# A change to a kernel

A Trainium2 kernel in raw Bass. Each change is traced through the code before it is run; then its result is given, and at the end why.

## The inputs

From the reference program:

~~~python
kernel_name = 'mk_adj_resnorm_d2_adj_r2_2f964a'
~~~

The reference program's inputs, by name, type and shape:

~~~text
x: float32 [4096, 128]
adj: float32 [4096, 4096]
L0_gnn_gat_W: float32 [3, 128, 128]
L0_gnn_gat_a: float32 [3, 256, 1]
L0_gnn_edge_Wih: float32 [384, 128]
L0_gnn_edge_Whh: float32 [384, 128]
L0_gnn_edge_bih: float32 [384]
L0_gnn_edge_bhh: float32 [384]
L0_gnn_node_Wih: float32 [384, 128]
L0_gnn_node_Whh: float32 [384, 128]
L0_gnn_node_bih: float32 [384]
L0_gnn_node_bhh: float32 [384]
L1_gnn_W_proj: float32 [128, 128]
L1_gnn_b_proj: float32 [128]
L1_gnn_W_gcn: float32 [128, 128]
L1_gnn_b_gcn: float32 [128]
~~~

## The kernel

This version passes the check below. Parts that the changes do not touch are left out, as marked.

~~~python
import math
from contextlib import ExitStack
import concourse.bass as bass
from concourse import mybir
ALU = mybir.AluOpType
ACT = mybir.ActivationFunctionType
AX_X = mybir.AxisListType.X
F32 = mybir.dt.float32
F32R = mybir.dt.float32r
BF16 = mybir.dt.bfloat16
I32 = mybir.dt.int32
P = 128
N = 4096
H = 128
HEADS = 3
NB = N // P
CHUNK = 4
CW = CHUNK * P
NCHUNK = NB // CHUNK
GRP = 8
NGRP = NB // GRP
QUARTER = N // 4
PIECE = 4
PW = PIECE * CW
NPIECE = NB // PIECE
NPIECES = NCHUNK * NPIECE
RING = 5
ALPHA = 0.2
NEG_INF = -9000000000000000.0
TOPK = 350
EPS = 1e-5
NPART = 3
NUV = 2 * HEADS
NST = 1 + NPART * NUV
ROWS = 32
LEVELS = 14
NLEV = HEADS * LEVELS
SPAN = 112.0
TOP = 57.0
SCORE_MAX = 65536.0
TINY = 1e-30
F8 = mybir.dt.float8e4
NE = 1 + HEADS
LOWEST = -3.0e38
KINDS = ("edge", "node")
SCRATCH = {
    "e_signed": (NUV, N),
    "ns_t": (P, N),
    "r_den": (HEADS, N),
    "y_t": (NB, P, HEADS * P),
    "adj_top_t": (NB, P, N),
    "shifts": (NCHUNK, 2 * HEADS * CHUNK, P),
}
class Mem:
    def __init__(self, nc, ctx, tag=""):
        self.nc, self.ctx, self.tag = nc, ctx, tag
    def sb(self, name, shape, dt=F32):
        return self.ctx.enter_context(self.nc.sbuf_tensor(self.tag + name, shape, dt))
    def ps(self, name, shape, dt=F32):
        return self.ctx.enter_context(self.nc.psum_tensor(self.tag + name, shape, dt))
def piece_of(n):
    c, g = divmod(n, NPIECE)
    return c, (g + {0: 1, NCHUNK - 1: NCHUNK - 1}.get(c, 0)) % NPIECE
def load_piece(engine, dram, pieces, loaded, n):
    c, g = piece_of(n)
    engine.dma_start(pieces[:, n % RING, :, :], dram["adj_c"][c, :, g * PIECE:(g + 1) * PIECE, :]).then_inc(loaded[n % RING], 16)
def loads_of(n):
    return 16 * (n // RING + (1 if n % RING else 0))
def wait_piece(engine, loaded, cleared, n):
    c, g = piece_of(n)
    if g == c:
        engine.wait_ge(cleared, CHUNK * (c + 1))
    else:
        engine.wait_ge(loaded[n % RING], loads_of(n))
# ... lines 75 to 80 stand in the diff
    def view(dims, dt=F32):
        nonlocal at
        n = math.prod(dims.values()) // (2 if dt == BF16 else 1)
        words, at = flat[:, 0, at:at + n], at + n
        names = list(dims)
        return (words if dt == F32 else words.bitcast(dt)).rearrange(f"p ({' '.join(names)}) -> p {' '.join(names)}", **dims)
    tables = {n: view({"t": NB, "h": HEADS}) for n in ("lev", "ref", "dist", "value")}
    tables["value_parts"] = view({"s": NPART, "t": NB, "h": HEADS}, BF16)
    tables["one_hot"] = view({"t": NB, "h": HEADS, "l": LEVELS}, BF16)
    tables["table"], tables["base"] = view({"h": HEADS, "l": LEVELS}), view({"h": HEADS})
    tables["minus_e"] = view({"t": NB, "h": NE})
    tables["top_col"], tables["back_col"] = view({"a": 1}), view({"a": 1})
    tables["parts"] = flat[:, RING - 1, 0:NPART * NB * NLEV // 2].bitcast(BF16).rearrange("p (t s h l) -> p t s h l", s=NPART, h=HEADS, l=LEVELS)
    return tables
def last_ns_in(ring):
    c = NCHUNK - 1
    return ring[:, SUMS_SLOT + c // PIECE, c % PIECE, :]
def support_phase(nc, sem, dram, keep):
    w_ready, x_t_ready, const_ready = sem("a_w"), sem("a_x_t"), sem("a_const")
    x_ready = [sem(f"a_x{s}") for s in range(RING)]
    exps, parts_made, small = sem("a_exps"), sem("a_parts"), sem("a_small")
    loaded = [sem(f"a_loaded{s}") for s in range(RING)]
    first_loaded = [sem(f"a_first_loaded{j}") for j in range(PIECE)]
    folded, folded_out, uv_done, uv_out, split = (sem("a_" + n) for n in ("folded", "folded_out", "uv_done", "uv_out", "split"))
    filled, cleared, masked, signed, ns_done, ns_out, pos_done, prod_out = (
        sem("a_" + n) for n in ("filled", "cleared", "masked", "signed", "ns_done", "ns_out", "pos_done", "prod_out"))
    e_sum, e_step, e_made, e_turned, ranged = (sem("a_" + n) for n in ("e_sum", "e_step", "e_made", "e_turned", "ranged"))
    flag_step, totals, topped, top_set, e_kept = (sem("a_" + n) for n in ("flag_step", "totals", "topped", "top_set", "e_kept"))
    uv_t_done, uv_t_out = sem("a_uv_t_done"), sem("a_uv_t_out")
    ns_stored = keep["ns_stored"]
    with ExitStack() as ctx:
        m = Mem(nc, ctx)
        pieces, x_t, last_ns = keep["ring"], keep["flat"][:, ES_AT:ES_AT + N], last_ns_in(keep["ring"])
        w_t = m.sb("w_t", [P, HEADS, H])
        a_sb = m.sb("a_sb", [P, HEADS, 2])
        w6 = m.sb("w6", [P, ROWS])
        uv = m.sb("uv", [P, NB, NUV])
        score, limits = m.sb("score", [P, NE]), m.sb("limits", [NE, 3])
        signs = m.sb("signs", [P, PW], F8)
        below_zero = m.sb("below_zero", [P, NPIECES])
        below = m.sb("below", [P, 1])
        prod_sb = [m.sb(f"prod_sb{b}", [P, CW]) for b in range(2)]
        ns_sb = [m.sb(f"ns_sb{b}", [P, CW]) for b in range(2)]
        e_scl = m.sb("e_scl", [NE, CW])
        e_sb = [m.sb(f"e_sb{b}", [NE, CW]) for b in range(2)]
        tops, lows = m.sb("tops", [NE, NCHUNK]), m.sb("lows", [NE, NCHUNK])
        found, held = m.sb("found", [NE, 3]), m.sb("held", [NE, 3])
        low, all_held = m.sb("low", [NE, 1]), m.sb("all_held", [NE, 1])
        top_diag, wide_ones = m.sb("top_diag", [NE, NE]), m.sb("wide_ones", [NE, P])
        safe = m.sb("safe", [1, 2])
        ns_ps = [m.ps(f"ns_ps{b}", [P, CW]) for b in range(2)]
        pos_ps = [m.ps(f"pos_ps{b}", [P, CW]) for b in range(2)]
        e_ps, e_t_ps, uv_ps, end_ps = (m.ps(n, [P, CW]) for n in ("e_ps", "e_t_ps", "uv_ps", "end_ps"))
        w6_ps = end_ps[:, 0:NUV]
        uv_turned = [t[:, :].rearrange("p (r q j) -> p r q j", q=CHUNK, j=ROWS) for t in (uv_ps, end_ps)]
        x_sb, uv_parts, ident, off_diag, ones, mask = (keep[k] for k in ("x_sb", "uv_parts", "ident", "off_diag", "ones", "mask"))
        e_cols, levels = keep["e_cols"], keep["levels"]
        table, base, top_col, back_col, lev, ref, dist, value, value_parts, one_hot, parts, minus_e = (
            keep["tables"][k] for k in ("table", "base", "top_col", "back_col", "lev", "ref", "dist", "value", "value_parts", "one_hot",
                                        "parts", "minus_e"))
        offsets, index = levels[:, 0:NLEV].rearrange("p (h l) -> p h l", h=HEADS), levels[:, 2 * NLEV:2 * NLEV + LEVELS]
        part = [uv_parts[:, :, 1 + k * NUV:1 + (k + 1) * NUV] for k in range(NPART)]
        block = ctx.enter_context(nc.Block())
        @block.sync
        def _(sp):
            for n in range(NPIECE):
                tiles = slice((n + 1) % NPIECE * PIECE, ((n + 1) % NPIECE + 1) * PIECE)
                if n >= RING:
# ... lines 149 to 155 stand in the diff
                    for j in range(PIECE):
                        sp.dma_start(pieces[:, 0, j, :], dram["adj_c"][0, :, PIECE + j, :]).then_inc(first_loaded[j], 16)
                if n == UV_AFTER:
                    sp.dma_start(x_t, dram["x_t"]).then_inc(x_t_ready, 16)
            for n in range(NPIECE, NPIECES):
                sp.wait_ge(masked, n - RING + 1)
                sp.wait_ge(signed, n - RING + 1)
                sp.wait_ge(ns_done, n - RING + 1)
                load_piece(sp, dram, pieces, loaded, n)
        @block.gpsimd
        def _(pool):
            pool.wait_ge(const_ready, 80)
            for n in range(NPIECES):
                c, g = piece_of(n)
                if g != c:
                    continue
                pool.wait_ge(loaded[n % RING], loads_of(n))
                for r in range(CHUNK):
                    one = pieces[:, n % RING, r, r * P:(r + 1) * P]
                    nc.gpsimd.tensor_tensor(one, one, off_diag[:, :], ALU.mult).then_inc(cleared, 1)
        @block.scalar
        def _(act):
            def count_below(n):
                if n:
                    wait_piece(act, loaded, cleared, n)
                if n:
                    act.wait_ge(signed, n)
                nc.scalar.activation(signs[:, :], pieces[:, n % RING, :, :].rearrange("p k n -> p (k n)"), ACT.Relu, scale=-1.0, saturate=False,
                                     accum_out=below_zero[:, n:n + 1]).then_inc(signed, 1)
            def ns_take_out(c):
                b, out = c % 2, ns_sb[c % 2][:, :] if c < NCHUNK - 1 else last_ns
                act.wait_ge(ns_done, NPIECE * (c + 1))
                if c == NCHUNK - 1:
                    act.wait_ge(masked, NPIECES)
                    act.wait_ge(signed, NPIECES)
                elif c >= 2:
                    act.wait_ge(ns_stored[b], 16 * (c // 2))
                nc.scalar.copy(out, ns_ps[b][:, :]).then_inc(ns_out, 1)
                act.wait_ge(ns_out, c + 1)
                act.dma_start(dram["ns_t"][:, c * CW:(c + 1) * CW], out).then_inc(ns_stored[b], 16)
            def pos_take_out(c):
                act.wait_ge(pos_done, c + 1)
# ... lines 198 to 203 stand in the diff
            act.dma_start(w_t[:, :, :], dram["gat_W_t"].rearrange("h g f -> g h f")).then_inc(w_ready, 16)
            act.dma_start(a_sb[:, :, :], dram["gat_a"]).then_inc(w_ready, 16)
            act.dma_start(ident[:, :], dram["ident"]).then_inc(const_ready, 16)
            act.dma_start(score[:, :], dram["score"]).then_inc(const_ready, 16)
            act.dma_start(limits[:, :], dram["limits"]).then_inc(const_ready, 16)
            act.dma_start(keep["levels"][:, :], dram["levels"]).then_inc(const_ready, 16)
            for n in range(NPIECES):
                count_below(n)
                c, g = divmod(n, NPIECE)
                if c and g == 0:
                    ns_take_out(c - 1)
                if c and g == 2:
                    pos_take_out(c - 1)
            pos_take_out(NCHUNK - 1)
            act.wait_ge(small, 11)
            nc.scalar.activation(value[:, :, :], dist[:, :, :], ACT.Exp, bias=top_col[:, :]).then_inc(exps, 1)
            act.wait_ge(e_kept, 2)
            nc.scalar.mul(minus_e[:, :, :], keep["e_cols"][:, :, :], -1.0).then_inc(exps, 1)
            act.wait_ge(ns_stored[0], 16 * (NCHUNK // 2))
            act.wait_ge(ns_stored[1], 16 * (NCHUNK // 2 - 1))
            ns_take_out(NCHUNK - 1)
        @block.vector
        def _(dve):
            nc.vector.memset(ones[:, :], 1.0).then_inc(filled, 1)
            nc.vector.memset(wide_ones[:, :], 1.0).then_inc(filled, 1)
            nc.vector.memset(uv_parts[:, :, :], 0.0).then_inc(filled, 1)
            nc.vector.memset(w6[:, :], 0.0).then_inc(folded_out, 1)
            dve.wait_ge(filled, 3)
            nc.vector.memset(uv_parts[:, :, 0:1], 1.0).then_inc(filled, 1)
            def make_mask(n):
                c, g = piece_of(n)
                if n:
                    wait_piece(dve, loaded, cleared, n)
                else:
                    for j in range(PIECE):
                        dve.wait_ge(first_loaded[j], 16)
                nc.vector.tensor_scalar(mask[:, c, g * PIECE:(g + 1) * PIECE, :], pieces[:, n % RING, :, :], 0.0, None, ALU.is_gt, saturate=False
                                        ).then_inc(masked, 1)
            def cut(tiles):
                n = tiles.stop - tiles.start
                nc.vector.tensor_tensor(one_hot[:, tiles, :, :], lev[:, tiles, :].unsqueeze(3).broadcast_to([P, n, HEADS, LEVELS]),
                                        index.unsqueeze(1).unsqueeze(1).broadcast_to([P, n, HEADS, LEVELS]), ALU.is_equal
                                        ).then_inc(parts_made, 1)
            def make_e(c):
                e = e_sb[c % 2]
                dve.wait_ge(e_sum, c + 1)
                if c:
                    dve.wait_ge(e_made, c)
                nc.vector.tensor_scalar(e_scl[:, :], e_ps[0:NE, :], ALPHA, None, ALU.mult).then_inc(e_step, 1)
                dve.wait_ge(e_step, c + 1)
                if c >= 2:
                    dve.wait_ge(e_turned, c - 1)
                    dve.wait_ge(ranged, 2 * (c - 1))
                nc.vector.tensor_tensor(e[:, :], e_ps[0:NE, :], e_scl[:, :], ALU.max).then_inc(e_made, 1)
                dve.wait_ge(e_made, c + 1)
                nc.vector.tensor_reduce(tops[:, c:c + 1], e[:, :], AX_X, ALU.max).then_inc(ranged, 1)
                nc.vector.tensor_reduce(lows[:, c:c + 1], e[:, :], AX_X, ALU.min).then_inc(ranged, 1)
            for n in range(MASKS_FIRST):
                make_mask(n)
                if n == UV_AFTER - 2:
                    dve.wait_ge(folded, 1)
                    dve.wait_ge(folded_out, 1)
                    nc.vector.tensor_copy(w6[:, 0:NUV], w6_ps).then_inc(folded_out, 1)
                if n == UV_AFTER:
                    dve.wait_ge(uv_t_done, 1)
                    for b in range(2):
                        nc.vector.tensor_copy(prod_sb[b][:, :], pos_ps[b][:, :]).then_inc(uv_t_out, 1)
            dve.wait_ge(uv_done, 1)
            for b in range(2):
                tiles = uv[:, b * NB // 2:(b + 1) * NB // 2, :].rearrange("p (q r) j -> p r q j", r=CHUNK)
                nc.vector.tensor_copy(tiles, uv_turned[b][:, :, :, 0:NUV]).then_inc(uv_out, 1)
            dve.wait_ge(uv_out, 2)
            dve.wait_ge(filled, 4)
            for k in range(NPART):
                nc.vector.tensor_copy(part[k], uv[:, :, :]).then_inc(split, 1)
                dve.wait_ge(split, 2 * k + 1)
                if k < NPART - 1:
                    nc.vector.tensor_tensor(uv[:, :, :], uv[:, :, :], part[k], ALU.subtract).then_inc(split, 1)
                    dve.wait_ge(split, 2 * k + 2)
            for n in range(MASKS_FIRST, NPIECES):
# ... lines 284 to 311 left out
            top = keep["e_max"][:, 1:NE].unsqueeze(1).broadcast_to([P, NB, HEADS])
            nc.vector.tensor_tensor(table[:, :, :], offsets, keep["e_max"][:, 1:NE].unsqueeze(2).broadcast_to([P, HEADS, LEVELS]), ALU.add
                                    ).then_inc(small, 1)
            nc.vector.tensor_scalar(base[:, :], keep["e_max"][:, 1:NE], TOP - SPAN * (LEVELS + 0.5), None, ALU.add).then_inc(small, 1)
            nc.vector.memset(top_col[:, :], TOP).then_inc(small, 1)
            nc.vector.memset(back_col[:, :], MARGIN - TOP).then_inc(small, 1)
            nc.vector.tensor_tensor(dist[:, :, :], top, e, ALU.subtract).then_inc(small, 1)
            dve.wait_ge(small, 5)
            nc.vector.tensor_scalar(lev[:, :, :], dist[:, :, :], 1.0 / SPAN, -0.5, ALU.mult, ALU.add).then_inc(small, 1)
            dve.wait_ge(small, 6)
            nc.vector.tensor_scalar(lev[:, :, :], lev[:, :, :], ROUND, None, ALU.add).then_inc(small, 1)
            dve.wait_ge(small, 7)
            nc.vector.tensor_scalar(lev[:, :, :], lev[:, :, :], -ROUND, 0.0, ALU.add, ALU.max).then_inc(small, 1)
            dve.wait_ge(small, 8)
            nc.vector.tensor_scalar(ref[:, :, :], lev[:, :, :], -SPAN, TOP - 0.5 * SPAN, ALU.mult, ALU.add).then_inc(small, 1)
            dve.wait_ge(small, 9)
            nc.vector.tensor_tensor(ref[:, :, :], ref[:, :, :], top, ALU.add).then_inc(small, 1)
            dve.wait_ge(small, 10)
            nc.vector.tensor_tensor(dist[:, :, :], e, ref[:, :, :], ALU.subtract).then_inc(small, 1)
            halves = [slice(0, NB // 2), slice(NB // 2, NB)]
            cut(halves[0])
            cut(halves[1])
            dve.wait_ge(exps, 1)
            for s in range(NPART):
                nc.vector.tensor_copy(value_parts[:, s, :, :], value[:, :, :]).then_inc(small, 1)
                dve.wait_ge(small, 12 + 2 * s)
                if s < NPART - 1:
                    nc.vector.tensor_tensor(value[:, :, :], value[:, :, :], value_parts[:, s, :, :], ALU.subtract).then_inc(small, 1)
                    dve.wait_ge(small, 13 + 2 * s)
            dve.wait_ge(parts_made, 2)
            for tiles in halves:
                n = tiles.stop - tiles.start
                for s in range(NPART):
                    nc.vector.tensor_tensor(parts[:, tiles, s, :, :], one_hot[:, tiles, :, :],
                                            value_parts[:, s, tiles, :].unsqueeze(3).broadcast_to([P, n, HEADS, LEVELS]), ALU.mult
                                            ).then_inc(parts_made, 1)
            dve.wait_ge(totals, 1)
            nc.vector.tensor_scalar(safe[:, 0:1], uv_ps[0:1, 0:1], 0.0, None, ALU.is_le).then_inc(flag_step, 1)
            nc.vector.tensor_scalar(safe[:, 1:2], uv_ps[0:1, 1:2], 3.0 * NE, None, ALU.is_ge).then_inc(flag_step, 1)
            dve.wait_ge(flag_step, 9)
            nc.vector.tensor_tensor(keep["flags"][0:1, 0:1], safe[:, 0:1], safe[:, 1:2], ALU.mult)
            nc.vector.tensor_copy(keep["flags"][0:1, 1:2], held[0:1, 1:2])
        @block.tensor
        def _(pe):
            def ns_products(n, first=0, end=PIECE):
                c, g = piece_of(n)
                at = n % NPIECE
                if at == 0 and first == 0 and c >= 2:
                    pe.wait_ge(ns_out, c - 1)
                if n:
                    wait_piece(pe, loaded, cleared, n)
                for j in range(first, end):
                    if n == 0:
                        pe.wait_ge(first_loaded[j], 16)
                    mm = nc.tensor.matmul(ns_ps[c % 2][:, :], x_sb[:, g * PIECE + j, :], pieces[:, n % RING, j, :], start=at == 0 and j == 0,
                                          stop=at == NPIECE - 1 and j == PIECE - 1)
                if end == PIECE:
                    mm.then_inc(ns_done, 1)
            def pos_products(c, first=0, end=NPIECE):
                pe.wait_ge(masked, NPIECE * c + end)
                if c == 0:
                    pe.wait_ge(split, 2 * NPART - 1)
                if c >= 2:
                    pe.wait_ge(prod_out, c - 1)
                for i in range(first * PIECE, end * PIECE):
                    q, k = i % CHUNK, piece_of(NPIECE * c + i // PIECE)[1] * PIECE + i % PIECE
                    mm = nc.tensor.matmul(pos_ps[c % 2][q * ROWS:(q + 1) * ROWS, :], uv_parts[:, k, :], mask[:, c, k, :],
                                          start=i < CHUNK, stop=i >= NB - CHUNK)
                if end == NPIECE:
                    mm.then_inc(pos_done, 1)
            def sum_e(c):
                pe.wait_ge(prod_out, c + 1)
                if c:
                    pe.wait_ge(e_made, c)
                else:
                    pe.wait_ge(const_ready, 80)
                nc.tensor.matmul(e_ps[0:NE, :], score[:, :], prod_sb[c % 2][:, :], start=True, stop=True).then_inc(e_sum, 1)
            def turn_e(c):
                pe.wait_ge(e_made, c + 1)
                for r in range(CHUNK):
# ... lines 392 to 399 stand in the diff
                    for h in range(HEADS):
                        last = nc.tensor.matmul(w6_ps[:, 2 * h:2 * h + 2], w_t[:, h, :], a_sb[:, h, :], start=True, stop=True)
                    last.then_inc(folded, 1)
            pe.wait_ge(folded_out, 2)
            pe.wait_ge(x_t_ready, 16)
            for c in range(NCHUNK):
                q = c % CHUNK
                last = nc.tensor.matmul(pos_ps[c // CHUNK][q * ROWS:(q + 1) * ROWS, :], w6[:, :], x_t[:, c * CW:(c + 1) * CW], start=True, stop=True)
            last.then_inc(uv_t_done, 1)
            for n in range(UV_AFTER + 1, NPIECE + 1):
                ns_products(n)
            pe.wait_ge(uv_t_out, 2)
            pe.wait_ge(const_ready, 80)
            for b in range(2):
                for r in range(CHUNK):
                    last = nc.tensor.transpose((uv_ps, end_ps)[b][:, r * P:(r + 1) * P], prod_sb[b][:, r * P:(r + 1) * P], ident[:, :])
            last.then_inc(uv_done, 1)
            end = NCHUNK - 1
            for c in range(1, NCHUNK):
                for g in range(NPIECE if c < end else LAST_EARLY):
                    if c > 1 or g:
                        ns_products(NPIECE * c + g)
                    if g == (1 if c > 1 else 2):
                        pos_products(c - 1)
                    if g == (3 if c < end else 2):
                        sum_e(c - 1)
                    if g == 6:
                        turn_e(c - 1)
            pos_products(end, 0, NPIECE - 1)
            turn_e(end - 1)
            at = NPIECE * end + LAST_EARLY
            ns_products(at, 0, 1)
            pos_products(end, NPIECE - 1)
            ns_products(at, 1, 2)
            sum_e(end)
            ns_products(at, 2)
            turn_e(end)
            ns_products(at + 1, 0, 1)
            pe.wait_ge(filled, 4)
            pe.wait_ge(top_set, 1)
            nc.tensor.matmul(end_ps[:, NE:2 * NE], wide_ones[:, :], top_diag[:, :], start=True, stop=True).then_inc(topped, 1)
            ns_products(at + 1, 1)
            ns_products(at + 2)
            pe.wait_ge(flag_step, 7)
            nc.tensor.matmul(uv_ps[0:1, 1:2], all_held[:, :], ones[0:NE, :], start=True, stop=True)
            nc.tensor.matmul(uv_ps[0:1, 0:1], below[:, :], ones[:, :], start=True, stop=True).then_inc(totals, 1)
            ns_products(NPIECE * end + LAST_EARLY + 3)
def signed_scores_phase(nc, sem, dram, keep):
    loaded = [sem("m_loaded0"), sem("m_loaded1")]
    cleared, masked, mask_free = sem("m_cleared"), sem("m_masked"), sem("m_mask_free")
    products_out = sem("m_products_out")
    e_sum, e_step, e_out = sem("m_e_sum"), sem("m_e_step"), sem("m_e_out")
    sel_loaded = sem("m_sel_loaded")
    e_stored = [sem("m_e_stored0"), sem("m_e_stored1")]
    with ExitStack() as ctx:
        m = Mem(nc, ctx)
        a_t = [m.sb(f"m_a_t{b}", [P, CHUNK, N]) for b in range(2)]
        pos = [m.sb(f"m_pos{b}", [P, CHUNK, GRP * P], BF16) for b in range(2)]
        neg = [m.sb(f"m_neg{b}", [P, CHUNK, GRP * P], BF16) for b in range(2)]
        prod_sb = [m.sb(f"m_prod_sb{b}", [P, 2, CW]) for b in range(2)]
        e_scl = m.sb("m_e_scl", [NUV, CW])
        e_sb = [m.sb(f"m_e_sb{b}", [NUV, CW]) for b in range(2)]
        pos_ps = [m.ps(f"m_pos_ps{b}", [P, CW]) for b in range(2)]
        neg_ps = [m.ps(f"m_neg_ps{b}", [P, CW]) for b in range(2)]
        e_ps = m.ps("m_e_ps", [P, CW])
        sel = m.sb("sel", [P, 2, NUV])
        uv_parts, off_diag = keep["uv_parts"], keep["off_diag"]
        block = ctx.enter_context(nc.Block())
        @block.sync
        def _(sp):
            def load(b, c):
                for r in range(CHUNK):
                    sp.dma_start(a_t[b][:, r, :],
                                 dram["adj_t"][bass.ds(c * CHUNK + r, 1), :, :].rearrange("a p n -> p (a n)")
                                 ).then_inc(loaded[b], 16)
            sp.wait_ge(keep["ns_stored"][1], 16 * (NCHUNK // 2))
            sp.dma_start(sel[:, :, :], dram["sel"]).then_inc(sel_loaded, 16)
            for b in range(2):
                load(b, b)
            with sp.Fori(0, NCHUNK // 2 - 1) as i:
# ... lines 480 to 491 left out
        def _(dve):
# ... lines 493 to 495 left out
            with dve.Fori(0, NCHUNK // 2) as i:
                for b in range(2):
# ... lines 498 to 505 left out
                    nc.vector.tensor_scalar(e_scl[:, :], e_ps[0:NUV, :], ALPHA, None, ALU.mult).then_inc(e_step, 1)
                    dve.wait_ge(e_step, c + 1)
                    dve.wait_ge(e_stored[b], 16 * (i + 1))
                    nc.vector.tensor_tensor(e_sb[b][:, :], e_ps[0:NUV, :], e_scl[:, :], ALU.max).then_inc(e_out, 1)
        @block.tensor
        def _(pe):
            pe.sem_inc(mask_free, 2)
            pe.wait_ge(sel_loaded, 16)
            with pe.Fori(0, NCHUNK // 2) as i:
                for b in range(2):
                    c = 2 * i + b
                    pe.wait_ge(products_out, 2 * (c + 1))
                    for g in range(NGRP):
                        pe.wait_ge(masked, NGRP * c + g + 1)
                        for j in range(GRP):
                            k = g * GRP + j
                            cols = slice(j * P, (j + 1) * P)
                            first, last = k == 0, k == NB - 1
                            nc.tensor.matmul(pos_ps[b][0:NST, :].rearrange("p (r n) -> p r n", n=P), uv_parts[:, k, 0:NST],
                                             pos[g % 2][:, :, cols], start=first, stop=last)
                            mm = nc.tensor.matmul(neg_ps[b][0:NST, :].rearrange("p (r n) -> p r n", n=P), uv_parts[:, k, 0:NST],
# ... lines 527 to 530 left out
                    nc.tensor.matmul(e_ps[0:NUV, :], sel[:, 0, :], prod_sb[b][:, 0, :], start=True, stop=False)
                    nc.tensor.matmul(e_ps[0:NUV, :], sel[:, 1, :], prod_sb[b][:, 1, :], start=False, stop=True
# ... lines 533 to 560 left out
    before = (b - 1) % parities
    return u + NUNIT - max(v for v in range(NUNIT) if slot_of(v, before) == slot_of(u, b))
def signed_attention_phase(nc, sem, dram, keep):
# ... lines 564 to 575 left out
    with ExitStack() as ctx:
# ... lines 577 to 593 left out
        x_sb, ident, den = keep["x_sb"], keep["ident"], keep["den"]
# ... lines 595 to 624 left out
        def _(act):
# ... lines 626 to 628 left out
            def make_bias(t, b, more=True):
                for k in range(4):
                    piece = slice(k * QUARTER, (k + 1) * QUARTER)
# ... lines 632 to 718 left out
        def _(pe):
# ... lines 720 to 729 left out
            def products(t, b, y, u):
                pe.wait_ge(scaled, NUNIT * t + u + 1 + ahead)
                for j in range(UNIT):
                    k = UNIT * u + j
                    mm = nc.tensor.matmul(y_ps[y][:, 0:HEADS * P], x_sb[:, k, :], s_t[u % S_SLOTS][:, j, :],
# ... lines 735 to 793 left out
def tail_programs(nc, sem, dram, keep, banks, m):
# ... lines 795 to 806 left out
    ring, flat, ident, diag, es, x1 = (keep[k] for k in ("ring", "flat", "ident", "diag", "es", "x_sb"))
# ... lines 808 to 814 left out
    buf = {name: ring[:, BUFFER_SLOTS[i // PIECE], i % PIECE, :] for i, name in enumerate(BUFFERS)}
# ... lines 816 to 829 left out
    def rows(c):
        return slice(c * CHUNK, (c + 1) * CHUNK)
    def part_rows(i):
        c, q, end = END_PARTS[i]
        return slice(c * CHUNK + q, c * CHUNK + end)
# ... lines 835 to 874 left out
    def sync_tail(sp):
        def load_unit(u):
            c, g = divmod(u, NPIECE)
            sp.dma_start(piece(u).rearrange("p (k n) -> p k n", n=CW), dram["adj_c"][c, :, g * PIECE:(g + 1) * PIECE, :]
# ... lines 879 to 995 left out
    def vector_tail(dve):
# ... lines 997 to 1039 left out
        def add_x1(i):
            tiles, (c, q, end) = part_rows(i), END_PARTS[i]
            dve.wait_ge(turned2, i + 1)
            nc.vector.tensor_tensor(x1[:, tiles, :], back_ps[i % 2][:, q * P:end * P].rearrange("p (r f) -> p r f", f=H), x1[:, tiles, :], ALU.add
                                    ).then_inc(y2_done, 1)
            dve.wait_ge(y2_done, i + 1)
            center(i, x1[:, tiles, :], mean2[:, tiles], centered2)
        def finish_y(i):
            tiles = part_rows(i)
            dve.wait_ge(squared2, tiles.stop)
            if i < ROOT_ON_ACT:
                t, v, out, at = newton2[:, tiles], var2[:, tiles], root2[:, tiles], ROOT_STEPS * i
                nc.vector.tensor_scalar(t, square_sums2[:, tiles], 1.0 / H, EPS, ALU.mult, ALU.add).then_inc(rooted2, 1)
                nc.vector.tensor_scalar(v, square_sums2[:, tiles], -0.5 / H, -0.5 * EPS, ALU.mult, ALU.add).then_inc(rooted2, 1)
# ... lines 1054 to 1063 left out
            else:
                nc.vector.tensor_scalar(var2[:, tiles], square_sums2[:, tiles], 1.0 / H, EPS, ALU.mult, ALU.add).then_inc(var_made, 1)
                dve.wait_ge(end_root, 2 * (i - ROOT_ON_ACT) + 1)
                nc.vector.reciprocal(root2[:, tiles], root2[:, tiles]).then_inc(end_root, 1)
                dve.wait_ge(end_root, 2 * (i - ROOT_ON_ACT) + 2)
            nc.vector.tensor_tensor(x1[:, tiles, :], x1[:, tiles, :], root2[:, tiles].unsqueeze(2).broadcast_to([P, tiles.stop - tiles.start, H]),
# ... lines 1070 to 1105 left out
    def tensor_tail(pe, combine, es_out):
# ... lines 1107 to 1146 left out
        def graph(u, i, q=0, end=CHUNK, tiles=range(PIECE)):
# ... lines 1148 to 1156 left out
            for j in tiles:
                k = g * PIECE + j
                mm = nc.tensor.matmul(f_ps[i % len(f_ps)][:, q * P:end * P], g_all[:, k, :], piece(u)[:, j * CW + q * P:j * CW + end * P],
                                      start=k == 0, stop=k == NB - 1)
            if tiles.stop == PIECE:
# ... lines 1162 to 1205 left out
        graph(5, 0, tiles=range(0, 2))
        project(end)
        graph(5, 0, tiles=range(2, PIECE))
# ... lines 1209 to 1227 left out
def middle_phase(nc, sem, dram, keep):
# ... lines 1229 to 1237 left out
    with ExitStack() as ctx:
        m = Mem(nc, ctx)
        mask, e_cols, e_max, ident, levels = (keep[k] for k in ("mask", "e_cols", "e_max", "ident", "levels"))
        x_sb, off_diag, es, ones = (keep[k] for k in ("x_sb", "off_diag", "es", "ones"))
        gat_w = m.sb("t_gat_w", [P, HEADS, H])
        table, base, back_col, parts, minus_e = (keep["tables"][k] for k in ("table", "base", "back_col", "parts", "minus_e"))
        sums_sb = [keep["ring"][0:NPART * NLEV, SUMS_SLOT + c // PIECE, c % PIECE, :] for c in range(NCHUNK)]
# ... lines 1245 to 1274 left out
        def _(sp):
# ... lines 1276 to 1282 left out
            for n in range(NPIECES):
# ... lines 1284 to 1286 left out
                if n >= A_RING:
                    sp.wait_ge(terms, PIECE * (n - A_RING + 1))
                else:
                    sp.wait_ge(sums_done, freed(piece_at(n), PW))
                sp.dma_start(piece(n), dram["adj_c"][c, :, g * PIECE:(g + 1) * PIECE, :]).then_inc(loaded[n % A_RING], 16)
# ... lines 1292 to 1381 left out
        def _(dve):
# ... lines 1383 to 1452 left out
            def make_terms(n):
                c, k = divmod(n, NB)
                g = k // PIECE
# ... lines 1456 to 1461 left out
                a = piece(at)[:, k % PIECE, :].unsqueeze(1).broadcast_to([P, HEADS, CW])
# ... lines 1463 to 1488 left out
        def _(pe):
# ... lines 1490 to 1528 left out
            for c in range(NCHUNK):
# ... lines 1530 to 1534 left out
                for k in range(NB):
                    n = NB * c + k
                    pe.wait_ge(terms, n + 1)
                    for h in range(HEADS):
                        mm = nc.tensor.matmul(y_ps[c % 2][h][:, :], x_sb[:, k, :], term(n)[:, h, :], start=k == 0, stop=k == NB - 1)
# ... lines 1540 to 1551 left out
def combine_phase(nc, sem, dram, keep):
    recip, turned, out, stored, w_ready = (sem("c_" + n) for n in ("recip", "turned", "out", "stored", "w"))
    loaded, supports, scaled, summed = [sem("c_loaded0"), sem("c_loaded1")], sem("c_supports"), sem("c_scaled"), sem("c_summed")
    with ExitStack() as ctx:
# ... lines 1556 to 1578 left out
        def _(dve):
# ... lines 1580 to 1584 left out
            for c in range(NCHUNK):
                b, cols = c % 2, slice(c * CW, (c + 1) * CW)
# ... lines 1587 to 1773 left out
    stage(0, 0, 0, before=False, after=True, long_before=False)
    stage(1, 1, 0, before=True, after=True, long_before=False)
# ... lines 1776 to 1779 left out
def norm_phase(nc, sem, dram, keep):
# ... lines 1781 to 1783 left out
    with ExitStack() as ctx:
# ... lines 1785 to 1802 left out
        def _(dve):
            dve.wait_ge(keep["squared"], NB + 1)
            inverse_roots(nc, dve, var[:, :], root[:, :], keep["square_sums"][:, :], var_made, rooted)
            def finish_x(c):
                rows = slice(c * CHUNK, (c + 1) * CHUNK)
# ... lines 1808 to 1873 left out
def graph_phase(nc, sem, dram, keep, source):
# ... lines 1875 to 1882 left out
    with ExitStack() as ctx:
# ... lines 1884 to 1896 left out
        def _(sp):
# ... lines 1898 to 1906 left out
            for c in range(NCHUNK):
                rows = slice(c * CHUNK, (c + 1) * CHUNK)
# ... lines 1909 to 1917 left out
        def _(dve):
# ... lines 1919 to 1935 left out
            def finish(part, first, end):
                tiles = slice(first * CHUNK, end * CHUNK)
                dve.wait_ge(squared, end * CHUNK + 1)
                inverse_roots(nc, dve, var[:, tiles], root[:, tiles], square_sums[:, tiles], var_made, rooted, part)
                for c in range(first, end):
                    rows = slice(c * CHUNK, (c + 1) * CHUNK)
# ... lines 1942 to 1955 left out
        def _(act):
# ... lines 1957 to 1970 left out
            def take_root(part, first, end):
                tiles = slice(first * CHUNK, end * CHUNK)
                act.wait_ge(var_made, part + 1)
                nc.scalar.activation(root[:, tiles], var[:, tiles], ACT.Sqrt).then_inc(rooted, 1)
# ... lines 1975 to 2085 left out
def build(nc, dram):
    with ExitStack() as top:
# ... lines 2088 to 2109 left out
        keep["x_sb"] = keep["y_all"] = m.sb("x_sb", [P, NB, H])
        keep["uv_parts"] = m.sb("uv_parts", [P, NB, ROWS], BF16)
        with ExitStack() as ahead:
# ... lines 2113 to 2115 left out
            keep["ring"] = Mem(nc, ring).sb("pieces", [P, RING, PIECE, CW])
# ... lines 2117 to 2145 left out
def host_constants():
    import numpy as np
    ident = np.eye(P, dtype=np.float32)
    sel = np.zeros((P, 2, NUV), np.float32)
# ... lines 2150 to 2154 left out
    score = np.zeros((CHUNK, ROWS, NE), np.float32)
# ... lines 2156 to 2165 left out
def host_layout(inputs):
    import numpy as np
    adj, x = np.asarray(inputs["adj"]), np.asarray(inputs["x"])
    lay = {
        "x_t": x.T,
        "x_p": x.reshape(NB, P, H).transpose(1, 0, 2),
# ... lines 2172 to 2190 left out
    arrays, dram = {}, {}
    for name, a in {**host_layout(inputs), **host_constants()}.items():
        arrays["in_" + name] = a
        dram[name] = nc.dram_tensor("in_" + name, a.shape, mybir.dt.from_np(a.dtype), kind="ExternalInput").ap()
    for name, shape in SCRATCH.items():
        dram[name] = nc.dram_tensor("scratch_" + name, shape, F32, kind="Internal").ap()
# ... lines 2197 to 2199 left out
~~~

## The check

Each version is built for the chip and then run in the instruction-level simulator with its race detector on. The run must end, and the outputs must be finite and agree with the reference within bounds. A version can fail by a data race, a semaphore race, a deadlock, NaN or inf, wrong values, a read of memory that it has not written, or a refusal by the build. The simulator fills memory that was never written with NaN and refuses most reads of bytes that still belong to an earlier tile.

## Change 1, to the kernel above

~~~diff
--- before.py
+++ after.py
@@ -75,6 +75,7 @@
 UV_AFTER = NPIECE - 1
 MASKS_FIRST = UV_AFTER + 2
 LAST_EARLY = 4
+WARM = 8
 def tables_in(ring):
     flat = ring[:, :, :, :].rearrange("p s k n -> p s (k n)")
     at = 0
@@ -149,7 +150,8 @@
                     sp.wait_ge(masked, n - RING + 1)
                     sp.wait_ge(signed, n - RING + 1)
                     sp.wait_ge(ns_done, n - RING + 1)
-                sp.dma_start(x_sb[:, tiles, :], dram["x_p"][:, tiles, :]).then_inc(x_ready[n % RING], 16)
+                if n:
+                    sp.dma_start(x_sb[:, tiles, :], dram["x_p"][:, tiles, :]).then_inc(x_ready[n % RING], 16)
                 if n:
                     load_piece(sp, dram, pieces, loaded, n)
                 else:
@@ -198,6 +200,8 @@
                 if c >= 2:
                     act.wait_ge(e_sum, c - 1)
                 nc.scalar.copy(prod_sb[c % 2][:, :], pos_ps[c % 2][:, :]).then_inc(prod_out, 1)
+            for tiles in (slice(PIECE, PIECE + 1), slice(PIECE + 1, 2 * PIECE)):
+                act.dma_start(x_sb[:, tiles, :], dram["x_p"][:, tiles, :]).then_inc(x_ready[0], 16)
             for j in range(PIECE):
                 act.wait_ge(first_loaded[j], 16)
             act.dma_start(off_diag[:, :], dram["off_diag"]).then_inc(const_ready, 16)
@@ -392,8 +396,12 @@
                     at = (c * CHUNK + r) * NE
                     mm = nc.tensor.transpose(e_t_ps[:, at:at + NE], e_sb[c % 2][:, r * P:(r + 1) * P], ident[0:NE, 0:NE])
                 mm.then_inc(e_turned, 1)
+            pe.wait_ge(filled, 3)
+            zeros = uv_parts[:, :, :].rearrange("p k j -> p (k j)")
+            for n in range(WARM):
+                nc.tensor.matmul(e_ps[:, :], zeros[:, CW:CW + P], zeros[:, 0:CW], start=True, stop=True)
             for n in range(UV_AFTER + 1):
-                pe.wait_ge(x_ready[n % RING], 16 * (n // RING + 1))
+                pe.wait_ge(x_ready[n % RING], 16 * (n // RING + 1 + (n % RING == 0)))
                 ns_products(n)
                 if n == UV_AFTER - 3:
                     pe.wait_ge(w_ready, 32)
~~~

### Trace

1. Hunks in order.
 - Constants: `WARM = 8`, a new name.
 - Sync queue: the `x_p` load into `x_sb[:, tiles, :]` is now under `if n:`, so trip 0 issues none on `x_ready[0]`.
 - Scalar queue: two DMAs load `x_sb` tiles 4:5 and 5:8, each adding 16 to `x_ready[0]`.
 - Tensor queue: `pe.wait_ge(filled, 3)`, then eight matmuls into the `e_ps` bank with both operands from `uv_parts`; the `x_ready` wait gains 16 where `n % RING == 0`.

2. Are the moved tiles the right ones? For n = 0 the sync slice was `(n + 1) % NPIECE * PIECE`, that is 4 to 8, with NPIECE = 32/4 = 8. The scalar slices are 4:5 and 5:8, the same four tiles. `piece_of(0)` gives c = 0, g = 1, so `ns_products(0)` reads `x_sb[:, 4 + j, :]`. Coverage is unchanged.

3. Do the `x_ready` counts agree? UV_AFTER = 7, so the loop runs n = 0..7.
 - n = 0 waits 16*(0+1+1) = 32, and two DMAs supply 32.
 - n = 1 and n = 4 wait 16, one sync DMA each.
 - n = 5 waits 16*(1+1+1) = 48: 32 plus the sync DMA of trip 5.
 - n = 6 and n = 7 wait 32 on slots 1 and 2, two sync DMAs each.
 Every total is reached.

4. Could trip 5's sync DMA fill the wait for 32 early? Before it, sync executes `sp.wait_ge(ns_done, n - RING + 1)` with value 1. `ns_done` reaches 1 only from `mm.then_inc(ns_done, 1)` in `ns_products(0)`, which follows the PE wait for 32. The third DMA is therefore issued after that wait has passed. The Trainium skill's DMA page says only the full increment means the data landed; here the full sum of both DMAs is required, so sharing one semaphore is sound.

5. Are the warm matmuls legal? `uv_parts` is [128, 32, 32] BF16, so `zeros` is [128, 1024]. The stationary operand is columns 512:640 (128 wide), the moving operand columns 0:512. The output `e_ps[:, :]` is [128, 512] F32, 2 KiB, one bank. Shapes and types fit.

6. Does the `e_ps` write collide with a reader? The readers are in `make_e`, after `dve.wait_ge(e_sum, c + 1)`. `e_sum` comes from a later PE matmul in `sum_e`, and the PSUM and TensorE pages state that matmuls complete in program order. `sum_e(0)` has `start=True`, so the warm result is overwritten where it is used. Nothing is found here.

7. Is `uv_parts` written before the warm read? DVE issues memsets on `ones`, `wide_ones` and `uv_parts`, each adding 1 to `filled`. The value 3 needs all three, since the fourth increment is behind `dve.wait_ge(filled, 3)`. The zeros are present when PE passes.

8. Does anything write those bytes while the warm matmuls read them? After the same threshold, DVE runs `nc.vector.memset(uv_parts[:, :, 0:1], 1.0).then_inc(filled, 1)`. In flattened columns this writes k*32 for k = 0..31: 0, 32, 64, ..., 992. The moving operand 0:512 contains sixteen of these (0 to 480). The stationary operand 512:640 contains four (512, 544, 576, 608).

9. Is that memset ordered against the reads? Its only preceding wait is `filled >= 3`, which PE waits on too, so both engines are released by the same increment. PE does not wait for 4 before the warm loop; its `pe.wait_ge(filled, 4)` stands much later, ahead of the `topped` matmul. The warm matmuls carry no `then_inc`, and DVE's only wait before that memset is on `filled`, which no PE instruction increments, so DVE has not waited for them. The architecture page says engines run in parallel and synchronize only through semaphores. The read and the write of the same SBUF bytes are unordered in both directions.

10. Could another chain order them? DVE's later waits, such as `folded` in the mask loop, come after the memset in its program. The `folded_out` memset signals PE before the memset of ones and says nothing about it. No chain is left.

11. Later writers: `part[k]` copies follow `dve.wait_ge(uv_done, 1)`, and `uv_done` comes from PE transposes after the warm loop. Those are ordered.

12. The warm values are 0 or 1 and are thrown away, so no wrong number follows and nothing blocks. The remaining fault is the unordered pair of step 9, present on every schedule because no edge exists at all. The race detector should report PE's read of `uv_parts` against DVE's memset of column 0, early in the first phase. The forecast is a data race.

Verdict before the run: it fails with a data race (chance of passing: 4 in 100).

### Result

The version failed with a data race.

~~~text
RaceCondition: Single-core race (core 0)
READ(uv_parts) without proper synchronization with prior op WRITE(uv_parts) which is DVE instruction #5, but this READ is only synchronized with DVE instructions through #3.
Prior Instruction I-626 : DVE Memset wait:S[a_filled]>=3 out=[dt.bfloat16@uv_parts_set:[[1024, 128], [32, 32]]] mode=Const constant=16256  update:S[a_filled]++1
Current Instruction I-921 :  PE Matmult wait:S[a_filled]>=3 out=[dt.float32@e_ps_set:[[512, 128], [1, 512]]] in=[dt.bfloat16@uv_parts_set:[[1024, 128], [1, 512]], dt.bfloat16@uv_parts_set+512:[[1024, 128], [1, 128]]] start_tensor_calc=True stop_tensor_calc=True tile_size=(128, 128) tile_position=(0, 0) 
~~~

## Trying a fix

Step 9 found it. I-626 is the DVE memset of `uv_parts[:, :, 0:1]`, instruction #5, behind `filled >= 3`. I-921 is a warm matmul released at the same 3, which covers DVE only through #3. The warm loop has to wait for the fourth increment.

~~~diff
--- before.py
+++ after.py
@@ -397,5 +397,5 @@
                     mm = nc.tensor.transpose(e_t_ps[:, at:at + NE], e_sb[c % 2][:, r * P:(r + 1) * P], ident[0:NE, 0:NE])
                 mm.then_inc(e_turned, 1)
-            pe.wait_ge(filled, 3)
+            pe.wait_ge(filled, 4)
             zeros = uv_parts[:, :, :].rearrange("p k j -> p (k j)")
             for n in range(WARM):
~~~

The fourth increment of `filled` comes from the memset of column 0 itself, so both writes precede the warm reads. DVE reaches that memset without needing PE, so no deadlock arises. The operands now hold zeros and ones, giving finite sums that `sum_e(0)` overwrites with `start=True`. The later `part[k]` copies stay behind `uv_done`. The remaining risk is a fault hidden by the first one, such as the shared `x_ready[0]`, whose counts 32 and 48 agree. Chance of passing: 93 in 100.

The patched version passed the check.

The run confirms that waiting for the fourth `filled` increment closes the race and that the check finds no second fault behind it; it was not run on a chip. The patch cures the fault and gives up the overlap of the first warm matmuls with the column memset. The forecast's "finite sums that `sum_e(0)` overwrites" holds for rows 0:NE only; the other rows of `e_ps` keep their sums, which no printed line reads.

## Why change 1 failed

The deciding rule is that of the Trainium skill's architecture page: engines run in parallel and are ordered only through semaphores. A wait for a count orders the reader after the writes that the count includes, and after nothing issued behind them.

Before the change, the first printed PE reads of `uv_parts` were in `pos_products(0)`. That waits for `split` >= 5, and DVE makes those increments only after its own `dve.wait_ge(filled, 4)`, so the column memset had finished.

On a chip the access is truly unordered, but the matmuls would read 0 or 1 in the touched columns. Their result in `e_ps` is overwritten by `sum_e` with `start=True` in rows 0:NE, the rows that `make_e` reads. By the printed code no output depends on it, so only the checker objects; a chip run was not run.

The trace in hindsight. The trace's forecast was right. Steps 8 and 9 decided it, and their recount holds: sixteen written columns lie in 0:512 and four in 512:640.

Step 10 says "The `folded_out` memset signals PE before the memset of ones"; that is right for the second `uv_parts` memset, since `w6` is cleared before it in program order.

The patched version bears out steps 3 to 6 in the simulator: the `x_ready` counts of 32 and 48 are reached, the two scalar-queue loads are accepted, and the full-bank `e_ps` writes raise nothing. Step 12's "0 or 1" holds for the operands only: each warm matmul sums over 128 partitions, so an element of its result can be as large as 128. That the result is not used fits the printed code.

To carry over. When a new reader of a buffer is added behind a counting semaphore, list every write to the bytes it reads, not only the first fill, and check that each is ordered with the read: counted by the awaited value, ordered through another wait, or made to wait for the read.
